# A change to a kernel

A Trainium2 kernel in raw Bass. Each change is traced through the code before it is run; then its result is given, and at the end why.

## The inputs

From the reference program:

~~~python
kernel_name = 'mk_flamingo_gated_d1_seqx_r4_3d1d4a'
~~~

The reference program's inputs, by name, type and shape:

~~~text
x: float32 [8, 512, 256]
ctx_1024: float32 [8, 512, 256]
g_xattn: float32 [1]
g_ffn: float32 [1]
L0_xattn_w_q: float32 [256, 256]
L0_xattn_b_q: float32 [256]
L0_xattn_w_k: float32 [256, 256]
L0_xattn_b_k: float32 [256]
L0_xattn_w_v: float32 [256, 256]
L0_xattn_b_v: float32 [256]
L0_xattn_w_o: float32 [256, 256]
L0_xattn_b_o: float32 [256]
L0_ffn_gate_w: float32 [8, 256]
L0_ffn_expert_w: float32 [8, 256, 256]
~~~

## The kernel

This version passes the check below. Parts that the changes do not touch are left out, as marked.

~~~python
from contextlib import ExitStack
import concourse.bass as bass
from concourse import mybir
ALU = mybir.AluOpType
ACT = mybir.ActivationFunctionType
F32 = mybir.dt.float32
F32R = mybir.dt.float32r
BF16 = mybir.dt.bfloat16
I32 = mybir.dt.int32
U32 = mybir.dt.uint32
AX_X = mybir.AxisListType.X
P = 128
EPS = 1e-5
NEG = -1e30
def bank_uses(short, pairs, banks):
    use, at = [], 0
# ... lines 17 to 20 left out
    last = {u: n for n, u in enumerate(use)}
    before = [last[u - banks] if u >= banks else last[at + u - banks] - len(use) for u in use]
    assert at % banks == 0
    return [u % banks for u in use], before
def attention_moe_kernel(nc, x, ctx, g_xattn, g_ffn, w_q, b_q, w_k, b_k, w_v, b_v, w_o, b_o,
                         gate_w, expert_w, out):
    B, T, D = x.shape
    E = gate_w.shape[0]
    HD = 16
    KD = D // P
    TT = T // P
    NT = B * TT
    PAIRS = P // (2 * HD)
    KB = 64
    NKB = T // KB
    TILES = KD * NKB * PAIRS
    BLOCKS = KD * NKB
    BANKS = 4
# ... lines 39 to 49 stand in the diff
    GC = P // TT
    ROUTE_STEPS = 6
    ROUTED = STEPS * SLOTS
    KEY_BLOCKS = 0, 7, 1, 6, 2, 5, 3, 4
    SHORT = [T - KB * kb <= T // 2 for _ in range(KD) for kb in KEY_BLOCKS]
    BANK_OF, READ_BEFORE = bank_uses(SHORT, PAIRS, BANKS)
    AT_CTX = 0, 1
    AT_PROJ = (7, 9), (12, 15), (33, 36), (43, 46)
    AT_XHAT = 28, 24
# ... lines 59 to 61 left out
    AT_GATE, AT_LOGITS, AT_RANK = 37, 43, 51
    AT_ATTN = 43, 11
    AT_X_STATS = 8, 13, 15, 19
# ... lines 65 to 71 stand in the diff
    PROJ = ("k", 0), ("k", 1), ("q", 0), ("q", 1)
    def queries(kb):
        return T - KB * kb
# ... lines 75 to 80 left out
    with ExitStack() as es:
# ... lines 82 to 84 left out
        def sb(name, shape, dt=F32):
            return es.enter_context(nc.sbuf_tensor(name, shape, dt))
        def sem(name):
            return es.enter_context(nc.semaphore(name))
        x_ring = sb("x_ring", [P, 4 * TT, D])
        ctx_in = sb("ctx_in", [P, TT, D])
        xhat = sb("xhat", [P, TT, D])
        ctxT = sb("ctxT", [P, KD, T])
        xhatT = sb("xhatT", [P, KD, T])
        split = sb("split", [P, 4, 2, T], F32R)
        kstack = [sb(f"kstack{h}", [P, PAIRS, 2, T], F32R) for h in range(KD)]
        qstack = [sb(f"qstack{h}", [P, PAIRS, T], F32R) for h in range(KD)]
        v_rows = sb("v_rows", [P, 2, NKB, 2 * PAIRS, 2 * HD])
# ... lines 98 to 103 left out
        wq = sb("wq", [P, KD, D])
        wk = sb("wk", [P, KD, D])
        wv = sb("wv", [P, KD, D])
        wo = sb("wo", [P, KD, D])
        bq = sb("bq", [P, KD])
        bk = sb("bk", [P, KD])
        bv_all = sb("bv_all", [P, 2, D])
        bo_all = sb("bo_all", [P, D])
        gates_in = sb("gates_in", [P, 2])
        gates = sb("gates", [P, 2])
        identity = sb("identity", [P, P])
# ... lines 115 to 117 left out
        stats = sb("stats", [P, TT, 6])
# ... lines 119 to 124 left out
        gate_rows = sb("gate_rows", [E, D])
        gateT = sb("gateT", [P, KD, GC])
        expert_rows = split[:].rearrange("p j h t -> p (j h t)").bitcast(F32).rearrange(
            "p (e d) -> p e d", d=D)
        expertT = sb("expertT", [P, KD, E, D])
# ... lines 130 to 135 stand in the diff
        top_rank = sb("top_rank", [P, TT])
        onehot = sb("onehot", [P, TT, E], BF16)
# ... lines 138 to 146 left out
        padding = sb("padding", [P, ROW])
# ... lines 148 to 163 left out
        pad_row = sb("pad_row", [1, E], I32)
        rows_in = sb("rows_in", [P, SLOTS, ROW])
        v_flat = v_rows[:].rearrange("p a k g d -> p (a k g d)")
        h_rows = v_flat[:, 0:SLOTS * D].rearrange("p (s d) -> p s d", d=D)
        hT = v_flat[:, SLOTS * D:(SLOTS + 4) * D].rearrange("p (s k t) -> p s k t", s=4, k=KD)
        scores_ps = es.enter_context(nc.psum_tensor("scores_ps", [P, BANKS, T], F32))
        attn_ps = es.enter_context(nc.psum_tensor("attn_ps", [P, KD, T], F32))
# ... lines 171 to 183 stand in the diff
        ln_stats = sem("ln_stats")
        ln_mean_var = sem("ln_mean_var")
# ... lines 186 to 192 left out
        xhatT_filled = [sem(f"xhatT_filled{k}") for k in range(KD)]
        xhatT_copied = [sem(f"xhatT_copied{k}") for k in range(KD)]
# ... lines 195 to 201 stand in the diff
        scores_done = sem("scores_done")
        half_scored = [sem(f"half_scored{h}") for h in range(KD)]
# ... lines 204 to 211 left out
        expertT_filled = sem("expertT_filled")
        expertT_copied = sem("expertT_copied")
# ... lines 214 to 219 stand in the diff
        x1_stats = sem("x1_stats")
        x1_mean_var = sem("x1_mean_var")
        x1_var_eps = sem("x1_var_eps")
        x1_rstd = sem("x1_rstd")
# ... lines 224 to 233 left out
        regions_stored = sem("regions_stored")
        padding_ready = sem("padding_ready")
        padding_stored = sem("padding_stored")
        counts_filled = sem("counts_filled")
# ... lines 238 to 249 stand in the diff
        out_rows = out.rearrange("b t d -> (b t) d")
        y_banks = attn_ps[:, 1], misc_ps[:, 0]
        hT_banks = [scores_ps[:, i, 0:D] for i in range(4)]
        expert_banks = [attn_ps[:, 0, 0:D], attn_ps[:, 1, 0:D], misc_ps[:, 0, 0:D], misc_ps[:, 1, 0:D]]
        block = es.enter_context(nc.Block())
        @block.sync
        def _(sp):
            def on_all(v):
                return v.rearrange("(a n) -> a n", a=1).partition_broadcast(P)
            def load_x(c):
                sp.dma_start(x_ring[:, bass.ds(TT * (c % 4), TT), :],
                             x_t[bass.ds(c, 1)].rearrange("a p t d -> (a p) t d")).then_inc(x_loaded, 16)
            def load_ctx(c):
                sp.dma_start(ctx_in[:], ctx_t[bass.ds(c, 1)].rearrange("a p t d -> (a p) t d"))\
                    .then_inc(ctx_loaded, 16)
            def store_split(c, j):
# ... lines 266 to 312 stand in the diff
                    load_ctx(b + 2)
# ... lines 314 to 333 stand in the diff
            sp.wait_ge(regions_stored, 16 * NT + 16)
            sp.wait_ge(plan_ready, 2)
            def load_tile(i, s, first):
                at = sp.value_load(tile_row[0:1, bass.ds(SLOTS * i + s, 1)], min_val=0,
                                   max_val=E * REGION)
                if not first:
                    sp.wait_ge(row_stored[s], 16 * i)
                sp.dma_start(rows_in[:, s, :], regions[bass.ds(at, P), :]).then_inc(tile_loaded[s], 16)
# ... lines 342 to 346 left out
            for s in range(SLOTS):
                sp.wait_ge(row_stored[s], 16 * STEPS)
        @block.gpsimd
        def _(pool):
# ... lines 351 to 358 left out
            for rows, base, done in ((P, KB, consts_zeroed), (KB, 0, consts_ready)):
# ... lines 360 to 362 left out
                last.then_inc(done, 1)
                pool.wait_ge(done, 2 if rows == P else 1)
# ... lines 365 to 380 left out
            nc.gpsimd.iota(padding[:, ID:ID + 1].bitcast(U32), pattern=[[0, 1]], base=B * T,
                           channel_multiplier=1).then_inc(padding_ready, 1)
            nc.gpsimd.affine_select(out=upto[:], in_=upto[:], compare_op=ALU.is_ge, fill=0.0, base=0,
                                    pattern=[[1, E], [-1, E]], channel_multiplier=0)
# ... lines 385 to 392 stand in the diff
            def x_row(c, t):
                return x_ring[:, bass.ds(TT * (c % 4) + t, 1), :].rearrange("p a d -> p (a d)")
            def centre(c, ts):
                if 0 in ts:
                    for k in range(KD):
                        pool.wait_ge(xhatT_filled[k], c)
# ... lines 399 to 419 left out
            def x1_rstd_of(c):
                pool.wait_ge(x1_var_eps, c + 1)
                nc.gpsimd.tensor_tensor(x1_rows[:, :, RSTD], x1_eps[:], minus_half[:], ALU.pow)\
                    .then_inc(x1_rstd, 1)
            def scatter(c, t):
                if t == 0:
# ... lines 426 to 431 stand in the diff
            def scale_v(b, blk):
                if blk < 0:
# ... lines 434 to 444 left out
                nc.gpsimd.tensor_tensor(v_scaled[:, slot], rows,
                                        z_inv[:, slot, :].unsqueeze(2).to_broadcast([P, PAIRS, 2 * HD]),
                                        ALU.mult).then_inc(v_scaled_done, 1)
            def iteration(b, first=False, ln=True):
                for blk in range(BLOCKS):
# ... lines 450 to 460 left out
                        if blk in (9, 11):
                            normalise_x(b + 2, range(blk - 9, blk - 7))
# ... lines 463 to 473 stand in the diff
                iteration(b)
# ... lines 475 to 479 left out
            for t in range(TT):
# ... lines 481 to 487 stand in the diff
                    .then_inc(row_stored[s], 16)
            last_id = nc.gpsimd.to_reg(B * T - 1)
            with pool.Fori(1, STEPS + 1) as count:
                for s in range(SLOTS):
                    store_tile(count, s)
        @block.tensor
        def _(pe):
# ... lines 495 to 499 left out
            def transpose_ctx(c, k):
                if k == 0:
                    pe.wait_ge(ctx_loaded, 16 * (c + 1))
                    if not (isinstance(c, int) and c < 2):
                        pe.wait_ge(seen_ready, c - 1)
                    elif c == 1:
                        pe.wait_ge(proj_lo[3], c)
                transposes(misc_ps[:, k], ctx_in, k).then_inc(ctxT_filled[k], 1)
            def transpose_xhat(c, k):
                pe.wait_ge(xhat_ready, c + 1)
                if k == 1 or isinstance(c, int) and c < 2:
                    pe.wait_ge(proj_lo[k], c + 1)
                else:
                    pe.wait_ge(y_added[1], c - 1)
                transposes(misc_ps[:, k], xhat, k).then_inc(xhatT_filled[k], 1)
            def project(c, j, k):
                a, m = PROJ[j]
                src, w = (ctxT, wk) if a == "k" else (xhatT, wq)
                if k == 0:
                    for i in range(KD):
                        pe.wait_ge(ctxT_copied[i] if a == "k" else xhatT_copied[i], c + 1)
                    if j == 3:
                        pe.wait_ge(proj_lo[2], c + 1)
                half = nc.tensor.matmul(misc_ps[:, PROJ_BANK[j], :], w[:, k, P * m:P * (m + 1)], src[:, k, :],
                                        start=(k == 0), stop=(k == KD - 1))
                if k == KD - 1:
                    half.then_inc(proj_filled[j], 1)
            def project_v(c, i, t):
                if t == 0:
                    if i == 1:
                        pe.wait_ge(v_copied[0], c + 1)
                    elif not (isinstance(c, int) and c == 0):
                        pe.wait_ge(attn_copied[0], c)
                cols = slice(P * (2 * i + t), P * (2 * i + t + 1))
                for k in range(KD):
                    last = nc.tensor.matmul(attn_ps[:, 0, D * t:D * (t + 1)], ctxT[:, k, cols],
                                            wv[:, k, :], start=(k == 0), stop=(k == KD - 1))
                if t == 1:
                    last.then_inc(v_filled[i], 1)
            def project_out(c, i, t, bank_free=None, count=0):
                if t == 0:
# ... lines 541 to 543 left out
                    else:
                        pe.wait_ge(bank_free, count)
# ... lines 546 to 553 left out
            def transpose_x1(c, k, bank_free=None, count=0):
                for i in range(2):
                    pe.wait_ge(y_added[i], c + 1)
                if k == 1 and bank_free is not None:
                    pe.wait_ge(bank_free, count)
# ... lines 559 to 634 left out
            def prepare(c, n):
                for k in range(KD):
                    if n == AT_CTX[k]:
                        transpose_ctx(c, k)
                    if n == AT_XHAT[k]:
                        transpose_xhat(c, k)
                    for j in range(4):
                        if n == AT_PROJ[j][k]:
                            project(c, j, k)
                for i in range(2):
                    for t in range(2):
                        if n == AT_V[i][t]:
                            project_v(c, i, t)
# ... lines 648 to 671 left out
            def iteration(b, first=False, prep=True):
                for n in range(TILES):
# ... lines 674 to 681 left out
                    elif n in AT_EXPERT:
                        e = AT_EXPERT.index(n)
                        if e == 0:
                            pe.wait_ge(experts_in, 32)
                            pe.wait_ge(xhatT_copied[1], B)
                        elif e == 1:
                            pe.wait_ge(y_added[1], B - 1)
                        elif e == 5:
                            pe.wait_ge(logits_read, B - 1)
                        else:
# ... lines 692 to 709 stand in the diff
                iteration(b)
# ... lines 711 to 717 left out
            transpose_x1(B - 1, 1, expertT_copied, E)
# ... lines 719 to 721 left out
            pe.wait_ge(seen_ready, B + 1)
# ... lines 723 to 736 stand in the diff
                    pe.wait_ge(expert_read[s + 4], i)
                for k in range(KD):
# ... lines 739 to 753 stand in the diff
                step(i)
# ... lines 755 to 768 stand in the diff
            def split_hi(c, j):
# ... lines 770 to 776 stand in the diff
            def copy_attn(b, h):
                act.wait_ge(pv_done, BLOCKS * b + NKB * (h + 1))
                nc.scalar.copy(attnT[:, h, :], attn_ps[:, h, :]).then_inc(attn_copied[h], 1)
            def exps(b, n, first):
                blk, g = divmod(n, PAIRS)
                slot = blk % RING
                act.wait_ge(max_done, TILES * b + n + 1)
# ... lines 784 to 786 left out
                nc.scalar.activation(probs[:, slot, g, 0:L], score_columns(n, L), ACT.Exp,
                                     bias=neg_max[:, slot, g:g + 1],
                                     accum_out=z_sum[:, slot, g:g + 1]).then_inc(exp_done, 1)
            def prepare(c, n):
                if n == AT_CTX[0]:
                    if not (isinstance(c, int) and c == 0):
                        act.wait_ge(v_filled[1], c)
                    copy(ctxT[:, 0, :], misc_ps[:, 0, :], ctxT_filled[0], c + 1, ctxT_copied[0])
                if n == AT_XHAT[0]:
                    if not (isinstance(c, int) and c == 0):
                        act.wait_ge(proj_filled[3], c)
                    copy(xhatT[:, 0, :], misc_ps[:, 0, :], xhatT_filled[0], c + 1, xhatT_copied[0])
                for j in range(4):
                    if n == AT_PROJ[j][1]:
                        split_hi(c, j)
            def copy_x1T(c, k):
                copy(x1T[:, k, :], (attn_ps[:, 1, :], misc_ps[:, 1, :])[k], x1T_filled[k], c + 1,
# ... lines 804 to 820 stand in the diff
                        copy_x1T(b - 1, AT_X1T.index(n))
                    if n == AT_GATE and not first:
                        copy_logits(b - 1)
# ... lines 824 to 831 stand in the diff
            iteration(B - 1, last=True)
            copy_attn(B - 1, 1)
# ... lines 834 to 864 stand in the diff
                nc.vector.scalar_tensor_tensor(
                    split_order(split[:, j, 1, :], j), natural(misc_ps[:, PROJ_BANK[j], :]),
                    (bk if a == "k" else bq)[:, m:m + 1],
                    split_order(split[:, j, 0, :], j).bitcast(F32), ALU.add, ALU.subtract).then_inc(proj_lo[j], 1)
            def copy_v(c, i, s):
                if s == 0:
                    dve.wait_ge(v_filled[i], c + 1)
                for head in range(2):
                    dst = v_rows[64 * head:64 * (head + 1), bass.ds(c % 2, 1),
                                 4 * i + s:4 * i + s + 3:2, :, HD * head:HD * (head + 1)]
                    src = attn_ps[64 * s:64 * (s + 1), 0, :].rearrange(
                        "p (t g s d) -> p s t g d", t=2, s=2, d=HD)[:, head]
                    bias = bv_all[64 * s:64 * (s + 1)].rearrange(
                        "p t (g s d) -> p s t g d", s=2, d=HD)[:, head]
                    last = nc.vector.tensor_tensor(dst.rearrange("p a t g d -> p (a t) g d"), src,
                                                   bias, ALU.add)
                if s == 1:
                    last.then_inc(v_copied[i], 1)
            def add_y(b, i):
                dve.wait_ge(y_filled[i], b + 1)
                if i == 0:
                    dve.wait_ge(resid_ready, b + 1)
                    dve.wait_ge(regions_stored, 16 * TT * b + 16)
# ... lines 888 to 893 left out
            def finish(c, n):
# ... lines 895 to 921 left out
                if n == AT_LOGITS:
                    dve.wait_ge(logits_filled, c + 1)
                    nc.vector.reduce_max(best[:], logits, AX_X).then_inc(route, 1)
                if n == AT_LOGITS + 1:
# ... lines 926 to 929 left out
                    nc.vector.tensor_tensor(ranked[:], ranked[:], first_wins[:], ALU.mult)\
                        .then_inc(route, 1)
                if n == AT_LOGITS + 2:
                    after(c, 2)
                    nc.vector.reduce_max(top_rank[:], ranked[:], AX_X).then_inc(route, 1)
                if n == AT_LOGITS + 3:
# ... lines 936 to 941 stand in the diff
                        .then_inc(rank_read, 1)
                    with nc.allow_low_precision(reason="counts up to NT, exact in bfloat16"):
                        nc.vector.reduce_sum(batch_seen[:], onehot[:].rearrange("p t e -> p e t"), AX_X)\
                            .then_inc(route, 1)
                if n == AT_RANK + 1:
                    dve.wait_ge(rank_read, c + 1)
                    nc.vector.tensor_tensor(place[:], place[:], onehot[:], ALU.mult).then_inc(route, 1)
                if n == AT_RANK + 2:
                    after(c, 5)
                    nc.vector.reduce_sum(dest_f[:], place[:], AX_X).then_inc(route, 1)
# ... lines 952 to 956 left out
            def maxes(b, n, first):
                blk, g = divmod(n, PAIRS)
                L = queries(KEY_BLOCKS[blk % NKB])
                if not SHORT[blk]:
                    dve.wait_ge(scores_done, TILES * b + n + 1)
                    nc.vector.tensor_reduce(neg_max[:, blk % RING, g:g + 1], score_columns(n, L),
                                            AX_X, ALU.max, negate=True).then_inc(max_done, 1)
                elif n % 2 == 0:
                    dve.wait_ge(scores_done, TILES * b + n + 2)
                    both = scores_ps[:, BANK_OF[n], :].rearrange("p (a q) -> p a q", a=2)[:, :, 0:L]
                    nc.vector.tensor_reduce(neg_max[:, blk % RING, g:g + 2], both,
                                            AX_X, ALU.max, negate=True).then_inc(max_done, 2)
            def invert_z(b, blk):
                if blk < 0:
                    b, blk = b - 1, blk + BLOCKS
                dve.wait_ge(exp_done, TILES * b + PAIRS * (blk + 1))
                nc.vector.reciprocal(z_inv[:, blk % RING, :], z_sum[:, blk % RING, :])\
                    .then_inc(zinv_done, 1)
            def layernorm(c, n):
                if n in AT_X_STATS:
                    t = AT_X_STATS.index(n)
                    if t == 0:
                        dve.wait_ge(x_loaded, 16 * (c + 1))
                    row = x_ring[:, bass.ds(TT * (c % 4) + t, 1), :].rearrange("p a d -> p (a d)")
# ... lines 981 to 1001 left out
            def prepare(c, n):
                if n == AT_CTX[1]:
                    if not (isinstance(c, int) and c == 0):
                        dve.wait_ge(v_filled[1], c)
                    dve.wait_ge(ctxT_filled[1], c + 1)
                    nc.vector.tensor_copy(ctxT[:, 1, :], misc_ps[:, 1, :]).then_inc(ctxT_copied[1], 1)
                if n == AT_XHAT[1]:
                    dve.wait_ge(xhatT_filled[1], c + 1)
                    if not (isinstance(c, int) and c == 0):
                        dve.wait_ge(proj_filled[3], c)
                    nc.vector.tensor_copy(xhatT[:, 1, :], misc_ps[:, 1, :]).then_inc(xhatT_copied[1], 1)
                for j in range(4):
                    if n == AT_PROJ[j][1] + LO_LATER:
                        split_lo(c, j)
                for i in range(2):
# ... lines 1017 to 1026 stand in the diff
                        layernorm(b + 2, n)
# ... lines 1028 to 1041 stand in the diff
                iteration(b)
            iteration(B - 2, ln=False)
# ... lines 1044 to 1057 left out
            nc.vector.tensor_tensor(pad_row[:], counts, region_base[0:1, 0, :], ALU.add)\
                .then_inc(plan_ready, 1)
# ... lines 1060 to 1069 left out
            then(nc.vector.tensor_tensor(in_region[:], tile_no[:, :, 0], first_tile[:], ALU.subtract))
            then(nc.vector.scalar_tensor_tensor(in_region[:], expert_f[:], float(E), in_region[:],
                                                ALU.is_lt, ALU.mult))
            then(nc.vector.scalar_tensor_tensor(row_f[:], expert_f[:], float(REGION // P), in_region[:],
                                                ALU.mult, ALU.add))
# ... lines 1075 to 1107 stand in the diff
def kernel(**inputs):
    import numpy as _np
# ... lines 1110 to 1124 left out
~~~

## The check

Each version is built for the chip and then run in the instruction-level simulator with its race detector on. The run must end, and the outputs must be finite and agree with the reference within bounds. A version can fail by a data race, a semaphore race, a deadlock, NaN or inf, wrong values, a read of memory that it has not written, or a refusal by the build. The simulator fills memory that was never written with NaN and refuses most reads of bytes that still belong to an earlier tile.

## Change 1, to the kernel above

~~~diff
--- before.py
+++ after.py
@@ -39,11 +39,11 @@
     RING = 4
     LAG = 3
     SCALE = HD ** -0.5
-    WEIGHT_DMAS = 4 + 2 * KD + 2 + 1 + 2
     STACK_DMAS = 2 * 2 * 4
     assert SCALE == 0.25 and KD == 2 and NKB == 8 and TT == 4 and E == 8 and B >= 3
     ROW = D + 4
     ID, MEAN, VAR, RSTD = D, D + 1, D + 2, D + 3
+    SHIFT = MEAN
     REGION = B * T + P
     SLOTS = 8
     STEPS = -(-(NT + E) // SLOTS)
@@ -65,7 +65,8 @@
     AT_X_VAR = 22, 25
     AT_X1_STATS = 25, 26, 27, 29
     AT_X1_VAR = 31, 32
-    LO_LATER = 2
+    LO_LATER = 3
+    AT_IDENTITY = 8, 10
     AT_EXPERT = 22, 28, 33, 38, 44, 50, 55, 60
     EXPERT_BANK = 1, 0, 0, 0, 0, 1, 1, 1
     PROJ_BANK = 0, 1, 0, 0
@@ -130,6 +131,7 @@
         first_wins = sb("first_wins", [P, TT, E])
         x1_rows = sb("x1_rows", [P, TT, ROW])
         x1T = sb("x1T", [P, KD, T])
+        gated_identity = xhat[:, 0:KD, :]
         gate_mean = sb("gate_mean", [E, 1])
         best = sb("best", [P, TT])
         ranked = sb("ranked", [P, TT, E])
@@ -171,13 +173,19 @@
         misc_ps = es.enter_context(nc.psum_tensor("misc_ps", [P, 2, T], F32))
         split_dram = nc.dram_tensor("split_dram", [B, 4, 2, P, T], F32, kind="Internal").ap()
         regions = nc.dram_tensor("regions", [E * REGION + P, ROW], F32, kind="Internal").ap()
-        weights_in = sem("weights_in")
+        wk_loaded = sem("wk_loaded")
+        wq_loaded = sem("wq_loaded")
+        wv_loaded = sem("wv_loaded")
+        wo_loaded = sem("wo_loaded")
+        gates_loaded = sem("gates_loaded")
         experts_in = sem("experts_in")
         x_loaded = sem("x_loaded")
         ctx_loaded = sem("ctx_loaded")
         consts_zeroed = sem("consts_zeroed")
         consts_ready = sem("consts_ready")
-        zeros_ready = sem("zeros_ready")
+        kstack_zeroed = sem("kstack_zeroed")
+        v_zeroed = sem("v_zeroed")
+        gateT_zeroed = sem("gateT_zeroed")
         gates_ready = sem("gates_ready")
         wq_scaled = sem("wq_scaled")
         wo_scaled = sem("wo_scaled")
@@ -195,7 +203,7 @@
         proj_filled = [sem(f"proj_filled_{a}{m}") for a, m in PROJ]
         proj_hi = [sem(f"proj_hi_{a}{m}") for a, m in PROJ]
         proj_lo = [sem(f"proj_lo_{a}{m}") for a, m in PROJ]
-        split_stored = [sem(f"split_stored{h}") for h in range(KD)]
+        split_stored = [sem(f"split_stored_{a}{m}") for a, m in PROJ]
         stack_loaded = [sem(f"stack_loaded{h}") for h in range(KD)]
         v_filled = [sem(f"v_filled{i}") for i in range(2)]
         v_copied = [sem(f"v_copied{i}") for i in range(2)]
@@ -214,6 +222,9 @@
         gateT_filled = sem("gateT_filled")
         gateT_copied = sem("gateT_copied")
         gate_step = sem("gate_step")
+        gated_identity_zeroed = sem("gated_identity_zeroed")
+        gated_identity_ready = sem("gated_identity_ready")
+        shift_ready = sem("shift_ready")
         gate_centred = sem("gate_centred")
         x1T_filled = [sem(f"x1T_filled{k}") for k in range(KD)]
         x1T_copied = [sem(f"x1T_copied{k}") for k in range(KD)]
@@ -238,12 +249,11 @@
         plan = sem("plan")
         plan_ready = sem("plan_ready")
         tile_loaded = [sem(f"tile_loaded{s}") for s in range(SLOTS)]
-        h_ready = [sem(f"h_ready{s}") for s in range(SLOTS)]
-        hT_filled = [sem(f"hT_filled{s}") for s in range(SLOTS)]
-        hT_copied = [sem(f"hT_copied{s}") for s in range(SLOTS)]
-        expert_filled = [sem(f"expert_filled{s}") for s in range(SLOTS)]
+        h_ready = sem("h_ready")
+        hT_filled = sem("hT_filled")
+        hT_copied = sem("hT_copied")
+        expert_filled = sem("expert_filled")
         expert_read = [sem(f"expert_read{s}") for s in range(SLOTS)]
-        row_ready = [sem(f"row_ready{s}") for s in range(SLOTS)]
         row_stored = [sem(f"row_stored{s}") for s in range(SLOTS)]
         x_t = x.rearrange("b (t p) d -> b p t d", p=P)
         ctx_t = ctx.rearrange("b (t p) d -> b p t d", p=P)
@@ -266,47 +276,57 @@
                 sp.wait_ge(proj_lo[j], c + 1)
                 sp.wait_ge(proj_hi[j], c + 1)
                 sp.dma_start(split_dram[bass.ds(c, 1), j].rearrange("a h p t -> (a p) h t"),
-                             split[:, j].bitcast(F32)).then_inc(split_stored[PROJ[j][1]], 16)
-            def load_stack(c, h):
-                for a, stack in enumerate((kstack[h], qstack[h])):
-                    for head in range(2):
-                        for prod in range(4):
-                            part = prod % 2 if a == 0 else prod // 2
-                            src = split_dram[bass.ds(c, 1), 2 * a + h, part].rearrange(
-                                "a (g s d) t -> s (a d) g t", s=2, d=HD)[head]
-                            row = 64 * head + HD * prod
-                            dst = stack[row:row + HD, :, head, :] if a == 0 else stack[row:row + HD, :, :]
-                            sp.dma_start(dst.bitcast(F32), src).then_inc(stack_loaded[h], 16)
-            load_ctx(0)
-            load_x(0)
-            sp.dma_start(gate_rows[:], gate_w).then_inc(experts_in, 16)
-            for dst, w in ((wk, w_k), (wv, w_v), (wq, w_q), (wo, w_o)):
-                sp.dma_start(dst[:], w.rearrange("(k p) n -> p k n", p=P)).then_inc(weights_in, 16)
-            for dst, v in ((bq, b_q), (bk, b_k)):
+                             split[:, j].bitcast(F32)).then_inc(split_stored[j], 16)
+            def load_stack(c, h, a, free=None, count=0):
+                stack = (kstack, qstack)[a][h]
+                sp.wait_ge(split_stored[2 * a + h], 16 * (c + 1))
+                if free is not None:
+                    sp.wait_ge(free, count)
+                for head in range(2):
+                    for prod in range(4):
+                        part = prod % 2 if a == 0 else prod // 2
+                        src = split_dram[bass.ds(c, 1), 2 * a + h, part].rearrange(
+                            "a (g s d) t -> s (a d) g t", s=2, d=HD)[head]
+                        row = 64 * head + HD * prod
+                        dst = stack[row:row + HD, :, head, :] if a == 0 else stack[row:row + HD, :, :]
+                        sp.dma_start(dst.bitcast(F32), src).then_inc(stack_loaded[h], 16)
+            def load_bias(dst, v, done):
                 for k in range(KD):
                     sp.dma_start(dst[:, k:k + 1], v.rearrange("(k p a) -> k p a", p=P, a=1)[k])\
-                        .then_inc(weights_in, 16)
+                        .then_inc(done, 16)
+            def load_weights(dst, w, done):
+                sp.dma_start(dst[:], w.rearrange("(k p) n -> p k n", p=P)).then_inc(done, 16)
+            load_ctx(0)
+            load_bias(bk, b_k, wk_loaded)
+            load_weights(wk, w_k, wk_loaded)
+            load_x(0)
+            load_bias(bq, b_q, wq_loaded)
+            load_weights(wq, w_q, wq_loaded)
+            sp.dma_start(gate_rows[:], gate_w).then_inc(experts_in, 16)
+            for i, g in enumerate((g_xattn, g_ffn)):
+                sp.dma_start(gates_in[:, i:i + 1], on_all(g)).then_inc(gates_loaded, 16)
+            load_weights(wv, w_v, wv_loaded)
             for i in range(2):
-                sp.dma_start(bv_all[:, i, :], on_all(b_v)).then_inc(weights_in, 16)
-            sp.dma_start(bo_all[:], on_all(b_o)).then_inc(weights_in, 16)
-            for i, g in enumerate((g_xattn, g_ffn)):
-                sp.dma_start(gates_in[:, i:i + 1], on_all(g)).then_inc(weights_in, 16)
+                sp.dma_start(bv_all[:, i, :], on_all(b_v)).then_inc(wv_loaded, 16)
+            store_split(0, 0)
+            load_weights(wo, w_o, wo_loaded)
+            sp.dma_start(bo_all[:], on_all(b_o)).then_inc(wo_loaded, 16)
+            load_stack(0, 0, 0)
+            store_split(0, 2)
             load_x(1)
+            load_stack(0, 0, 1)
             for k in range(KD):
                 sp.wait_ge(ctxT_filled[k], 1)
             load_ctx(1)
-            for j in (0, 1, 2):
-                store_split(0, j)
-            sp.wait_ge(split_stored[0], 32)
-            load_stack(0, 0)
+            store_split(0, 1)
             store_split(0, 3)
             def iteration(b, first=False, tokens=True, prep=True):
                 if not first:
                     sp.wait_ge(half_scored[1], b)
                 if tokens:
                     load_x(b + 2)
-                sp.wait_ge(split_stored[1], 32 * (b + 1))
-                load_stack(b, 1)
+                load_stack(b, 1, 0)
+                load_stack(b, 1, 1)
                 if tokens:
                     for k in range(KD):
                         sp.wait_ge(ctxT_filled[k], b + 2)
@@ -314,20 +334,20 @@
                 if prep:
                     for j in (0, 1, 2):
                         store_split(b + 1, j)
-                    sp.wait_ge(split_stored[0], 32 * (b + 2))
-                    sp.wait_ge(half_scored[0], b + 1)
-                    load_stack(b + 1, 0)
+                    load_stack(b + 1, 0, 0, half_scored[0], b + 1)
+                    load_stack(b + 1, 0, 1)
                     store_split(b + 1, 3)
             iteration(0, first=True)
             with sp.Fori(1, B - 2) as b:
                 iteration(b)
             iteration(B - 2, tokens=False)
-            sp.wait_ge(split_stored[1], 32 * B)
+            for j in range(4):
+                sp.wait_ge(split_stored[j], 16 * B)
             sp.dma_start(expert_rows, expert_w.rearrange("e (k p) h -> p (e k) h", p=P))\
                 .then_inc(experts_in, 16)
             iteration(B - 1, tokens=False, prep=False)
             sp.wait_ge(plan_ready, 1)
-            for e in range(E):
+            for e in range(E // 2):
                 at = sp.value_load(pad_row[0:1, e:e + 1], min_val=e * REGION, max_val=e * REGION + B * T)
                 sp.dma_start(regions[bass.ds(at, P), :], padding[:]).then_inc(padding_stored, 16)
             sp.wait_ge(padding_stored, 16 * E)
@@ -385,8 +405,6 @@
             nc.gpsimd.affine_select(out=earlier_bf[:], in_=earlier_bf[:], compare_op=ALU.is_gt, fill=0.0,
                                     base=0, pattern=[[1, P]], channel_multiplier=-1)\
                 .then_inc(consts_ready, 1)
-            pool.wait_ge(padding_ready, 1)
-            pool.dma_start(regions[E * REGION:E * REGION + P, :], padding[:]).then_inc(regions_stored, 16)
             def rstd_of(c):
                 pool.wait_ge(ln_var_eps, c + 1)
                 nc.gpsimd.tensor_tensor(rstd[:], var_eps[:], minus_half[:], ALU.pow).then_inc(ln_rstd, 1)
@@ -426,6 +444,7 @@
                     pool.wait_ge(padding_ready, 1)
                     pool.wait_ge(dest_ready, c + 1)
                     pool.wait_ge(x1_rstd, c + 1)
+                    pool.wait_ge(shift_ready, c + 1)
                 nc.gpsimd.indirect_dma_start(
                     regions[:, :], bass.IndirectOffsetOnAxis(ap=dest[:, t:t + 1], axis=0),
                     x1_rows[:, t, :], None).then_inc(regions_stored, 16)
@@ -463,11 +482,15 @@
                     if blk in (14, 15) and not first:
                         for t in range(2):
                             scatter(b - 1, 2 * (blk - 14) + t)
-            pool.wait_ge(wo_scaled, 1)
             rstd_of(0)
+            for i in range(2):
+                nc.gpsimd.memset(v_rows[:, i], 0.0).then_inc(v_zeroed, 1)
             rstd_of(1)
             centre(1, range(TT))
             normalise_x(1, range(TT))
+            pool.wait_ge(padding_ready, 1)
+            pool.dma_start(regions[E * REGION:E * REGION + P, :], padding[:]).then_inc(regions_stored, 16)
+            pool.wait_ge(wo_scaled, 1)
             residual(0, range(TT))
             iteration(0, first=True)
             with pool.Fori(1, B - 2) as b:
@@ -481,7 +504,7 @@
                 scatter(B - 1, t)
             def store_tile(count, s):
                 pool.wait_ge(padding_ready, 1)
-                pool.wait_ge(row_ready[s], count)
+                pool.wait_ge(expert_read[s], count)
                 nc.gpsimd.indirect_dma_start(
                     out_rows, bass.IndirectOffsetOnAxis(ap=rows_in[:, s, ID:ID + 1].bitcast(U32), axis=0),
                     rows_in[:, s, 0:D], None, bounds_check=last_id, oob_is_err=False)\
@@ -692,18 +715,30 @@
                             pe.wait_ge(expertT_copied, e)
                         transpose_expert(e)
             pe.wait_ge(consts_ready, 1)
+            transpose_ctx(0, 0)
+            transpose_ctx(0, 1)
+            pe.wait_ge(wk_loaded, 48)
+            for k in range(KD):
+                project(0, 0, k)
+            for k in range(KD):
+                project(0, 1, k)
+            transpose_xhat(0, 0)
+            transpose_xhat(0, 1)
+            pe.wait_ge(wq_scaled, 2)
+            for j in (2, 3):
+                for k in range(KD):
+                    project(0, j, k)
             pe.wait_ge(gate_centred, 1)
             for k in range(KD):
                 last = nc.tensor.transpose(attn_ps[:, 0, E * k:E * (k + 1)],
                                            gate_rows[:, P * k:P * (k + 1)], identity[0:E, 0:E])
             last.then_inc(gateT_filled, 1)
-            for n in range(TILES):
-                if n == 4:
-                    pe.wait_ge(weights_in, 16 * WEIGHT_DMAS)
-                    pe.wait_ge(wq_scaled, 2)
-                    pe.wait_ge(gateT_copied, 1)
-                prepare(0, n)
-            pe.wait_ge(zeros_ready, 1)
+            pe.wait_ge(wv_loaded, 48)
+            pe.wait_ge(gateT_copied, 1)
+            for i in range(2):
+                for t in range(2):
+                    project_v(0, i, t)
+            pe.wait_ge(kstack_zeroed, 2)
             pe.wait_ge(consts_ready, 2)
             iteration(0, first=True)
             with pe.Fori(1, B - 1) as b:
@@ -723,14 +758,14 @@
             nc.tensor.matmul(attn_ps[:, 0, 0:E], ones_bf[:], seen[:], start=True, stop=True)\
                 .then_inc(counts_filled, 1)
             def transpose_h(i, s):
-                pe.wait_ge(h_ready[s], i + 1)
+                pe.wait_ge(h_ready, SLOTS * i + s + 1)
                 for k in range(KD):
                     last = nc.tensor.transpose(hT_banks[s % 4][:, P * k:P * (k + 1)],
                                                h_rows[:, s, P * k:P * (k + 1)], identity[:])
-                last.then_inc(hT_filled[s], 1)
+                last.then_inc(hT_filled, 1)
             def times_expert(i, s, first):
                 e = pe.value_load(tile_expert[0:1, bass.ds(SLOTS * i + s, 1)], min_val=0, max_val=E - 1)
-                pe.wait_ge(hT_copied[s], i + 1)
+                pe.wait_ge(hT_copied, SLOTS * i + s + 1)
                 if s >= 4:
                     pe.wait_ge(expert_read[s - 4], i + 1)
                 elif not first:
@@ -739,15 +774,16 @@
                     last = nc.tensor.matmul(expert_banks[s % 4], hT[:, s % 4, k, :],
                                             expertT[:, k, bass.ds(e, 1), :].rearrange("p a f -> p (a f)"),
                                             start=(k == 0), stop=(k == KD - 1))
-                last.then_inc(expert_filled[s], 1)
+                last.then_inc(expert_filled, 1)
             pe.wait_ge(plan_ready, 2)
             transpose_h(0, 0)
+            transpose_h(0, 1)
             def step(i, first=False, last=False):
                 for s in range(SLOTS):
-                    if s < SLOTS - 1:
-                        transpose_h(i, s + 1)
+                    if s + 2 < SLOTS:
+                        transpose_h(i, s + 2)
                     elif not last:
-                        transpose_h(i + 1, 0)
+                        transpose_h(i + 1, s + 2 - SLOTS)
                     times_expert(i, s, first)
             step(0, first=True)
             with pe.Fori(1, STEPS - 1) as i:
@@ -755,14 +791,6 @@
             step(STEPS - 1, last=True)
         @block.scalar
         def _(act):
-            act.wait_ge(gateT_filled, 1)
-            nc.scalar.copy(gateT[:, :, 0:E], attn_ps[:, 0, 0:KD * E].rearrange("p (k e) -> p k e", k=KD))\
-                .then_inc(gateT_copied, 1)
-            act.wait_ge(weights_in, 16 * WEIGHT_DMAS)
-            nc.scalar.activation(gates[:], gates_in[:], ACT.Tanh).then_inc(gates_ready, 1)
-            nc.scalar.mul(wq[:], wq[:], SCALE).then_inc(wq_scaled, 1)
-            nc.scalar.mul(bq[:], bq[:], SCALE).then_inc(wq_scaled, 1)
-            act.wait_ge(wq_scaled, 2)
             def copy(dst, src, filled, count, copied):
                 act.wait_ge(filled, count)
                 nc.scalar.copy(dst, src).then_inc(copied, 1)
@@ -770,7 +798,7 @@
                 a, m = PROJ[j]
                 act.wait_ge(proj_filled[j], c + 1)
                 if not (isinstance(c, int) and c == 0):
-                    act.wait_ge(split_stored[m], 32 * c)
+                    act.wait_ge(split_stored[j], 16 * c)
                 nc.scalar.activation(split_order(split[:, j, 0, :], j), natural(misc_ps[:, PROJ_BANK[j], :]),
                                      ACT.Identity,
                                      bias=(bk if a == "k" else bq)[:, m:m + 1]).then_inc(proj_hi[j], 1)
@@ -804,17 +832,10 @@
                      x1T_copied[k])
             def copy_logits(c):
                 copy(logitsT[:], attn_ps[:, 1, 0:P], logitsT_filled, c + 1, logitsT_copied)
-            def copy_expert(e):
-                act.wait_ge(expertT_filled, e + 1)
-                nc.scalar.activation(expertT[:, :, e, :],
-                                     misc_ps[:, EXPERT_BANK[e], :].rearrange("p (k f) -> p k f", k=KD), ACT.Copy,
-                                     scale=gates[:, 1:2]).then_inc(expertT_copied, 1)
             def iteration(b, first=False, last=False):
                 for n in range(TILES):
                     if not last:
                         prepare(b + 1, n)
-                    elif n in AT_EXPERT:
-                        copy_expert(AT_EXPERT.index(n))
                     if n == AT_ATTN[1] and not first:
                         copy_attn(b - 1, 1)
                     if n in AT_X1T and not first:
@@ -824,8 +845,20 @@
                     if n == AT_ATTN[0]:
                         copy_attn(b, 0)
                     exps(b, n, first)
-            for n in range(TILES):
+            prepare(0, AT_CTX[0])
+            act.wait_ge(wk_loaded, 48)
+            prepare(0, AT_PROJ[0][1])
+            act.wait_ge(wq_loaded, 48)
+            nc.scalar.mul(wq[:], wq[:], SCALE).then_inc(wq_scaled, 1)
+            nc.scalar.mul(bq[:], bq[:], SCALE).then_inc(wq_scaled, 1)
+            act.wait_ge(wq_scaled, 2)
+            for n in (AT_XHAT[0], AT_PROJ[1][1], AT_PROJ[2][1], AT_PROJ[3][1]):
                 prepare(0, n)
+            act.wait_ge(gates_loaded, 32)
+            nc.scalar.activation(gates[:], gates_in[:], ACT.Tanh).then_inc(gates_ready, 1)
+            act.wait_ge(gateT_filled, 1)
+            nc.scalar.copy(gateT[:, :, 0:E], attn_ps[:, 0, 0:KD * E].rearrange("p (k e) -> p k e", k=KD))\
+                .then_inc(gateT_copied, 1)
             iteration(0, first=True)
             with act.Fori(1, B - 1) as b:
                 iteration(b)
@@ -834,31 +867,49 @@
             for k in range(KD):
                 copy_x1T(B - 1, k)
             copy_logits(B - 1)
-            with act.Fori(0, STEPS) as i:
+            act.wait_ge(plan_ready, 1)
+            for e in range(E // 2, E):
+                at = act.value_load(pad_row[0:1, e:e + 1], min_val=e * REGION, max_val=e * REGION + B * T)
+                act.dma_start(regions[bass.ds(at, P), :], padding[:]).then_inc(padding_stored, 16)
+            def normalise(i, s):
+                act.wait_ge(tile_loaded[s], 16 * (i + 1))
+                nc.scalar.activation(h_rows[:, s, :], rows_in[:, s, 0:D], ACT.Identity,
+                                     bias=rows_in[:, s, SHIFT:SHIFT + 1],
+                                     scale=rows_in[:, s, RSTD:RSTD + 1]).then_inc(h_ready, 1)
+            def step(i, last=False):
                 for s in range(SLOTS):
-                    copy(hT[:, s % 4].rearrange("p k t -> p (k t)"), hT_banks[s % 4], hT_filled[s], i + 1,
-                         hT_copied[s])
+                    copy(hT[:, s % 4].rearrange("p k t -> p (k t)"), hT_banks[s % 4], hT_filled,
+                         SLOTS * i + s + 1, hT_copied)
+                    if s + 4 < SLOTS:
+                        normalise(i, s + 4)
+                    elif not last:
+                        normalise(i + 1, s + 4 - SLOTS)
+            for s in range(4):
+                normalise(0, s)
+            with act.Fori(0, STEPS - 1) as i:
+                step(i)
+            step(STEPS - 1, last=True)
         @block.vector
         def _(dve):
-            for h in range(KD):
+            def zero_stack(h):
                 nc.vector.memset(kstack[h][0:64, :, 1, :].bitcast(F32), 0.0)
-                nc.vector.memset(kstack[h][64:128, :, 0, :].bitcast(F32), 0.0)
-            nc.vector.memset(gateT[:, :, E:], 0.0)
-            nc.vector.memset(v_rows[:], 0.0).then_inc(zeros_ready, 1)
-            dve.wait_ge(experts_in, 16)
-            nc.vector.reduce_sum(gate_mean[:], gate_rows[:], AX_X).then_inc(gate_step, 1)
-            dve.wait_ge(gate_step, 1)
-            nc.vector.tensor_scalar(gate_mean[:], gate_mean[:], 1.0 / D, None, ALU.mult)\
-                .then_inc(gate_step, 1)
-            dve.wait_ge(gate_step, 2)
-            nc.vector.tensor_scalar(gate_rows[:], gate_rows[:], gate_mean[:], None, ALU.subtract)\
-                .then_inc(gate_centred, 1)
-            dve.wait_ge(gates_ready, 1)
-            nc.vector.tensor_scalar(wo[:], wo[:], gates[:, 0:1], None, ALU.mult)
-            nc.vector.tensor_scalar(bo_all[:], bo_all[:], gates[:, 0:1], None, ALU.mult)\
-                .then_inc(wo_scaled, 1)
-            def tile_stats(c, t, row):
-                nc.vector.bn_stats(stats[:, t, :], row)
+                nc.vector.memset(kstack[h][64:128, :, 0, :].bitcast(F32), 0.0).then_inc(kstack_zeroed, 1)
+            def centre_gate():
+                dve.wait_ge(experts_in, 16)
+                nc.vector.memset(gateT[:, :, E:], 0.0).then_inc(gateT_zeroed, 1)
+                nc.vector.reduce_sum(gate_mean[:], gate_rows[:], AX_X).then_inc(gate_step, 1)
+                dve.wait_ge(gate_step, 1)
+                nc.vector.tensor_scalar(gate_mean[:], gate_mean[:], 1.0 / D, None, ALU.mult)\
+                    .then_inc(gate_step, 1)
+                dve.wait_ge(gate_step, 2)
+                nc.vector.tensor_scalar(gate_rows[:], gate_rows[:], gate_mean[:], None, ALU.subtract)\
+                    .then_inc(gate_centred, 1)
+            def scale_wo():
+                dve.wait_ge(gates_ready, 1)
+                dve.wait_ge(wo_loaded, 32)
+                nc.vector.tensor_scalar(wo[:], wo[:], gates[:, 0:1], None, ALU.mult)
+                nc.vector.tensor_scalar(bo_all[:], bo_all[:], gates[:, 0:1], None, ALU.mult)\
+                    .then_inc(wo_scaled, 1)
             def split_lo(c, j):
                 a, m = PROJ[j]
                 dve.wait_ge(proj_hi[j], c + 1)
@@ -936,6 +987,11 @@
                     after(c, 3)
                     nc.vector.tensor_tensor(onehot[:], ranked[:], over_experts(top_rank[:]), ALU.is_equal)\
                         .then_inc(onehot_ready, 1)
+                if n == AT_RANK - 1:
+                    dve.wait_ge(x1_rstd, c + 1)
+                    nc.vector.scalar_tensor_tensor(x1_rows[:, :, SHIFT], x1_rows[:, :, MEAN], -1.0,
+                                                   x1_rows[:, :, RSTD], ALU.mult, ALU.mult)\
+                        .then_inc(shift_ready, 1)
                 if n == AT_RANK:
                     dve.wait_ge(rank_filled, c + 1)
                     nc.vector.tensor_tensor(place[:], rank, region_base[:], ALU.add)\
@@ -1017,10 +1073,32 @@
                     for s in range(2):
                         if n == AT_V[i][1] + s:
                             copy_v(c, i, s)
+            def gate_identity(n):
+                if n == AT_IDENTITY[0]:
+                    for k in range(KD):
+                        dve.wait_ge(xhatT_filled[k], B)
+                    nc.vector.memset(gated_identity, 0.0).then_inc(gated_identity_zeroed, 1)
+                if n == AT_IDENTITY[1]:
+                    dve.wait_ge(gated_identity_zeroed, 1)
+                    for k in range(KD):
+                        last = nc.vector.tensor_scalar(gated_identity[:, k, P * k:P * (k + 1)],
+                                                       identity[:], gates[:, 1:2], None, ALU.mult)
+                    last.then_inc(gated_identity_ready, 1)
+            def copy_expert(e):
+                dve.wait_ge(expertT_filled, e + 1)
+                if e == 0:
+                    dve.wait_ge(gated_identity_ready, 1)
+                nc.vector.scalar_tensor_tensor(
+                    expertT[:, :, e, :], misc_ps[:, EXPERT_BANK[e], :].rearrange("p (k f) -> p k f", k=KD),
+                    gates[:, 1:2], gated_identity, ALU.mult, ALU.add).then_inc(expertT_copied, 1)
             def iteration(b, first=False, ln=True, prep=True):
                 for n in range(TILES):
                     if prep:
                         prepare(b + 1, n)
+                    else:
+                        gate_identity(n)
+                        if n in AT_EXPERT:
+                            copy_expert(AT_EXPERT.index(n))
                     if not first:
                         finish(b - 1, n)
                     if ln:
@@ -1028,14 +1106,28 @@
                     if n % PAIRS == 0 and not (first and n < 2 * PAIRS):
                         invert_z(b, n // PAIRS - 2)
                     maxes(b, n, first)
+            zero_stack(0)
             for n in range(TILES):
                 layernorm(0, n)
+            prepare(0, AT_CTX[1])
             normalise_first()
-            dve.wait_ge(zeros_ready, 1)
-            for n in range(TILES):
-                prepare(0, n)
+            centre_gate()
+            split_lo(0, 0)
+            split_lo(0, 1)
+            prepare(0, AT_XHAT[1])
+            zero_stack(1)
+            split_lo(0, 2)
+            split_lo(0, 3)
+            dve.wait_ge(v_zeroed, 1)
+            dve.wait_ge(wv_loaded, 48)
+            for i in range(2):
+                for s in range(2):
+                    copy_v(0, i, s)
             for n in range(TILES):
                 layernorm(1, n)
+            scale_wo()
+            dve.wait_ge(v_zeroed, 2)
+            dve.wait_ge(gateT_zeroed, 1)
             dve.wait_ge(consts_ready, 2)
             iteration(0, first=True)
             with dve.Fori(1, B - 2) as b:
@@ -1075,33 +1167,13 @@
             nc.vector.tensor_scalar(tile_expert[:], expert_f[:], float(E - 1), None, ALU.min)
             nc.vector.tensor_scalar(tile_row[:], row_f[:], float(P), None, ALU.mult)\
                 .then_inc(plan_ready, 1)
-            def normalise(i, s):
-                dve.wait_ge(tile_loaded[s], 16 * (i + 1))
-                nc.vector.tensor_scalar(h_rows[:, s, :], rows_in[:, s, 0:D], rows_in[:, s, MEAN:MEAN + 1],
-                                        rows_in[:, s, RSTD:RSTD + 1], ALU.subtract, ALU.mult)\
-                    .then_inc(h_ready[s], 1)
-            def weigh(i, s):
-                dve.wait_ge(expert_filled[s], i + 1)
-                nc.vector.scalar_tensor_tensor(h_rows[:, s, :], h_rows[:, s, :], gates[:, 1:2],
-                                               expert_banks[s % 4], ALU.mult, ALU.add)\
-                    .then_inc(expert_read[s], 1)
             def add_rows(i, s):
-                dve.wait_ge(expert_read[s], i + 1)
-                nc.vector.tensor_tensor(rows_in[:, s, 0:D], rows_in[:, s, 0:D], h_rows[:, s, :], ALU.add)\
-                    .then_inc(row_ready[s], 1)
-            def step(i, last=False):
+                dve.wait_ge(expert_filled, SLOTS * i + s + 1)
+                nc.vector.tensor_tensor(rows_in[:, s, 0:D], rows_in[:, s, 0:D], expert_banks[s % 4],
+                                        ALU.add).then_inc(expert_read[s], 1)
+            with dve.Fori(0, STEPS) as i:
                 for s in range(SLOTS):
-                    weigh(i, s)
-                    if s < SLOTS - 3:
-                        normalise(i, s + 3)
-                    elif not last:
-                        normalise(i + 1, s + 3 - SLOTS)
                     add_rows(i, s)
-            for s in range(3):
-                normalise(0, s)
-            with dve.Fori(0, STEPS - 1) as i:
-                step(i)
-            step(STEPS - 1, last=True)
 _INS = ["x", "ctx_1024", "g_xattn", "g_ffn", "L0_xattn_w_q", "L0_xattn_b_q", "L0_xattn_w_k",
         "L0_xattn_b_k", "L0_xattn_w_v", "L0_xattn_b_v", "L0_xattn_w_o", "L0_xattn_b_o",
         "L0_ffn_gate_w", "L0_ffn_expert_w"]
~~~

### Trace

**1. Hunks.**
- Constants: drops `WEIGHT_DMAS`; adds `SHIFT = MEAN`, `LO_LATER = 3`, `AT_IDENTITY`.
- `gated_identity` aliases `xhat[:, 0:KD, :]`.
- `weights_in` becomes five semaphores, `zeros_ready` three, and `split_stored` one per projection. `h_ready`, `hT_filled`, `hT_copied` and `expert_filled` become counters; `row_ready` goes.
- SP: reordered prologue, `load_stack` per operand, half the padding stores.
- Pool: memsets `v_rows`, moves the tail padding store, waits on `shift_ready` and `expert_read[s]`.
- PE: straight-line prologue, transposes two tiles ahead.
- ACT: new prologue, four padding stores, `normalise`.
- DVE: shift, gated identity, `copy_expert`, new prologue, single `add_rows`.

**2. DMA counts.** wk is 2 bias columns + 1 weight = 3 DMAs = 48. wq is 48; wv is 1 + 2 = 48; wo and `bo_all` give 32; the gates give 32. Every wait equals its full total. `bk` reaches DVE through `proj_hi`, incremented by ACT after `act.wait_ge(wk_loaded, 48)`. `bq` follows `wq_scaled` 2 the same way. `bv_all` has its own wait on DVE. All agree.

**3. Prologue, can it lock?** PE: `transpose_ctx` twice, projections 0 and 1 after both `ctxT_copied`, then `transpose_xhat(0, 0)`, which needs `proj_lo[0]` and `xhat_ready`. ACT does split_hi 0, scales wq, copies xhatT half 0, and only then does split_hi 1. PE fills half 0 before it needs `proj_lo[1]`, so ACT proceeds, DVE does `split_lo(0, 1)`, and PE fills half 1. DVE's `normalise_first` needs Pool's `rstd_of(0)`, now ahead of `wo_scaled`. Projection 3 waits `proj_lo[2]`, freeing bank 0. Then `gate_centred`, `gateT_filled`, `gateT_copied` and V follow; the ACT copy comes after split_hi 3, already fed. No cycle.

**4. Pool against DVE.** Pool runs rstd 0, memsets, rstd 1. DVE's `copy_v` needs `v_zeroed` 1, incremented before Pool stops in `rstd_of(1)`. Slot 1 is protected by `dve.wait_ge(v_zeroed, 2)` before iteration 0. `scale_wo` precedes iteration 0, and Pool waits for `wo_scaled` only after work that DVE has already released. PE's later use of wo follows maxes that DVE issues after the scaling.

**5. SP.** `store_split(0, 0)` needs `proj_lo[0]`; all earlier loads (ctx, wk, x, wq, gates, wv) are already issued. `load_x(1)` follows store 2, which needs nothing from batch 1. `load_stack(0, 0, 0)` against `zero_stack(0)`: head 0 DMAs write rows 0-63 at product index 0, while the memset takes rows 0-63 at index 1; head 1 mirrors this. The bytes are disjoint, and PE waits `kstack_zeroed` 2.

**6. Stores in the loop.** `split_stored[j]` reaches 16(c+1), and `load_stack` waits for it before SP issues the next store of that j. Batch b+1, half 0 waits `half_scored[0]` once, in front of both operands. `expert_rows` overwrites split only after all four reach 16B. Closed.

**7. `LO_LATER` 3.** The lows fall at 12, 18, 39, 49. PE consumers: xhat half 1 at 24 waits `proj_lo[1]`; projection 3 at 43 waits `proj_lo[2]`, for which DVE needs scores only through tile 39. After 49, bank 0 is next used for rank, whose PE lines are left out. `transpose_ctx` at the following n = 0 comes behind scores whose bank reuse depends on maxes beyond 49.

**8. Gated identity.** At n = 8 of iteration B-1, DVE waits `xhatT_filled[k]` B, the last transposes of xhat, so no printed reader remains. Memset at 8, blocks at 10 behind `gated_identity_zeroed`, use at 22. Each is [128, 2, 256], matching `expertT[:, :, e, :]`. Diagonal f = 128k + p meets contraction index 128k + p, so the matmul yields gate·(hW + h), the old value. One PSUM input, one SBUF: legal.

**9. Can `copy_expert` on DVE lock PE?** It precedes `finish` at the same n. At 28, PE needs `y_added[1]` B-1 for e = 1. `AT_X1_STATS` puts the third row tile at 27, so the second y half appears to be added by then; the exact line is left out. At 50, e = 5 needs `logits_read`; logits are consumed from 43 on, before 50. Experts 2, 3, 4, 6 and 7 wait `expertT_copied` e, from earlier copies. The x1 transpose that reuses bank 1 needs `y_added`, incremented after the copy at 22 in DVE order.

**10. Shift.** At 50 DVE waits `x1_rstd` c+1; the pow needs only variance from 31 and 32. Pool's call position is left out, but scatter needs it by block 14. The result (mean·-1)·rstd overwrites MEAN, and scatter waits `shift_ready`. It does not touch the `route` count. Whether the final `finish(B-1, n)` walk covers n = 50 is unseen. ACT then forms x·rstd + shift, as the Trainium skill's "ScalarE: Activation LUTs" gives for scale and bias.

**11. Expert loop, first trip.** ACT normalises 0-3; PE transposes 0, 1, 2, and `times_expert(0, 0)` waits `hT_copied` 1. For flat tile m, normalise(m) follows copy(m-4), and transpose(m) follows `times_expert(m-3)`, which waited copy(m-3): PSUM bank m%4 is free. hT slot m%4 was last read by `times_expert(m-4)`, issued before transpose(m), whose `hT_filled` ACT awaits; "TensorE: Matmul & The Clock Gate" states that matmuls complete in program order.

**12. Middle and last trips.** ACT at s = 4 wants tile (i+1, 0): this needs `row_stored[0]`, hence `expert_read[0]`, hence `times_expert(i, 0)`, already fed by copy 0. No cycle. h_rows slot reuse is covered by `hT_filled`. PE at s = 6, 7 starts (i+1, 0) and (i+1, 1); the last step skips them, and ACT skips s = 4-7. `add_rows` alone increments `expert_read[s]`, after reading the bank and writing `rows_in`, so both the store and bank reuse are covered.

**13. h_rows overlaps v_rows.** ACT now writes it. Its `tile_loaded` wait follows scatter completion, and ACT had already waited `pv_done`, which follows the scaled V reads. Closed.

**14. Padding stores.** SP issues four and ACT four; 8·16 = 128 matches `16 * E`. Both follow `plan_ready` 1. Regions are disjoint by e. The padding data is ordered through `regions_stored`, which DVE waited on.

**15. Removed names.** `tile_stats`, `weights_in` and `zeros_ready` have no printed use left. `tile_stats` attached no increment, consistent with dead code.

**16. Weighing.** No printed line leads to a failure. Riskiest are `copy_expert` on DVE at n = 28, closed by the statistics at 27, and the xhat alias, closed by `dve.wait_ge(xhatT_filled[k], B)`. What remains is unseen placement of rank and `x1_rstd_of`. The forecast is a pass.

Verdict before the run: it passes the check (chance of passing: 83 in 100).

### Result

The version failed with a semaphore race.

~~~text
SemaphoreRace: DVE (I-4283) waits for semaphore $106 x_loaded >= 32, which can be met by SP (I-83) (incremented it to 32) and also by SP (I-102) (incremented it to 48): on hardware the wait may pass after either.
~~~

## Trying a fix

The wait `x_loaded >= 32` is DVE's first in `layernorm(1, n)`. SP's `load_x(1)` brings the count to 32 and `load_x(2)`, in `iteration(0, first=True)`, to 48. With `first` set, no wait stands before `load_x(2)`. SP's last prologue gate, `proj_lo[3]`, comes before `layernorm(1, n)` on DVE. Formerly `load_x(1)` preceded stores whose `split_stored[0]` count of 32 SP awaited; their completion likely ordered its increments. The change moved `load_x(1)` behind `store_split(0, 2)`, so the waits in `load_stack` no longer cover it. The 48 is ordered after neither DVE's wait nor the 32. A repair can order one of them. Awaiting the 32 on SP does so directly; later loads follow `half_scored[1]`. The other printed counters show no such gap.

~~~diff
--- before.py
+++ after.py
@@ -321,4 +321,5 @@
             store_split(0, 1)
             store_split(0, 3)
+            sp.wait_ge(x_loaded, 32)
             def iteration(b, first=False, tokens=True, prep=True):
                 if not first:
~~~

`load_x(2)` is now issued only after both earlier loads have landed, so its increments follow all those that DVE's wait for 32 counts. SP issued `load_x(0)` and `load_x(1)` before the new wait and neither depends on later work, so no cycle arises. No buffer or semaphore is added. The remaining risk is a second fault hidden behind this one, in the left-out placement of `x1_rstd_of`, rank or `copy_expert`'s bank uses. Chance of passing: 76 in 100.

The patched version passed the check.

The run confirms that awaiting 32 on SP removes the race and that no other fault shows in the simulator; it was not run on a chip. The patch cures the fault. It holds back `load_x(2)`, and every DMA that SP issues after it, until loads 0 and 1 have landed; the reordered prologue stays. "SP's last prologue gate, `proj_lo[3]`" is inexact: `store_split(0, 3)` waits for `proj_hi[3]` after it. The forecast's remaining risk was a guess at left-out lines.

## Why change 1 failed

Where several DMAs raise one semaphore by 16 each, an increment that a wait did not count must be ordered after that wait or after the increments it counted; the message and this settled rule decide the case. The old order likely held because each engine's semaphore write lands after its earlier writes, as the Trainium skill's "DMA: Bandwidth & Descriptors" gives. A chip is exposed too (not run): one DMA engine may have added for both loads 1 and 2, another for neither, and DVE would read unlanded rows.

The trace in hindsight. The forecast of a pass was wrong, and so was step 16's "No printed line leads to a failure": the printed SP prologue leads to this one. Step 5 is the miss: "`load_x(1)` follows store 2, which needs nothing from batch 1". It checked whether SP could proceed, not whether load 1 had landed before load 2. Step 2 said "Every wait equals its full total" but covered only the new weight and gate semaphores; `x_loaded`, a running count with several loads in flight, was never counted. Step 5 also misnames an index: the 0 and 1 that keep the stack DMAs and the memset apart are the head index of `stack[row:row + HD, :, head, :]`, while `prod` picks rows; the bytes are disjoint as it says.

Listing SP's waits between the two loads would have shown it: `split_stored[2]` (its store issued earlier), `ctxT_filled`, and the `proj_lo` and `proj_hi` waits in the stores. None depends on load 1.

Step 6 checked the store counts and the `half_scored[0]` wait, and did not ask what else the removed `sp.wait_ge(split_stored[0], 32)` had ordered. Step 9 leaned on "the second y half appears to be added by then", a guess at an unprinted line. The patched version passed, but that does not turn the guess into a closure.

To carry over. When a prologue's DMAs and waits are reordered, list for every cumulative DMA semaphore what the issuing queue waits for between consecutive loads. The later load is safe if those waits show either that the consumer's wait has passed or that the loads which it counts have landed. A wait on a DMA issued before the earlier load cannot show that this load has landed.
